# A change to a kernel

A Trainium2 kernel in Tile. Each change is traced through the code before it is run; then its result is given, and at the end why.

## The inputs

The reference program's inputs, by name, type and shape:

~~~text
x: float32 [64, 256, 256]
adj: int32 [64, 256, 256]
L0_gnn_W1: float32 [256, 256]
L0_gnn_a1: float32 [512, 1]
L0_gnn_W2: float32 [256, 256]
L0_gnn_a2: float32 [512, 1]
L0_gnn_w_ff1: float32 [256, 1024]
L0_gnn_b_ff1: float32 [1024]
L0_gnn_w_ff2: float32 [1024, 256]
L0_gnn_b_ff2: float32 [256]
L0_gnn_g_ln1: float32 [256]
L0_gnn_b_ln1: float32 [256]
L0_gnn_g_ln2: float32 [256]
L0_gnn_b_ln2: float32 [256]
L1_gnn_Wq: float32 [256, 256]
L1_gnn_bq: float32 [256]
L1_gnn_Wk: float32 [256, 256]
L1_gnn_bk: float32 [256]
L1_gnn_Wv: float32 [4, 256, 256]
L1_gnn_bv: float32 [4, 256]
L1_gnn_Wo: float32 [256, 256]
L1_gnn_bo: float32 [256]
L1_gnn_W1: float32 [256, 1024]
L1_gnn_b1: float32 [1024]
L1_gnn_W2: float32 [1024, 256]
L1_gnn_b2: float32 [256]
L1_gnn_g1: float32 [256]
L1_gnn_beta1: float32 [256]
L1_gnn_g2: float32 [256]
L1_gnn_beta2: float32 [256]
~~~

## The kernel

This version passes the check below. Parts that the changes do not touch are left out, as marked.

~~~python
import math
from contextlib import ExitStack
from itertools import chain
import concourse.bass as bass
import concourse.tile as tile
from concourse import mybir
from concourse.masks import make_identity
from concourse._compat import with_exitstack
F32 = mybir.dt.float32
I32 = mybir.dt.int32
U8 = mybir.dt.uint8
U32 = mybir.dt.uint32
AF = mybir.ActivationFunctionType
ALU = mybir.AluOpType
AX = mybir.AxisListType
P = 128
NEG = -9000000000000000.0
ALPHA = 0.2
EPS = 1e-5
SAFE = 1e25
STEEP = 30.0
# ... lines 22 to 28 stand in the diff
    nc = tc.nc
    B, N, D = out.shape
    NPAIR = B // 2
    KC = D // P
    FF = t["L0_gnn_w_ff1"].shape[1]
    NF = FF // P
    R = t["L1_gnn_Wv"].shape[0]
    H = 8
    DH = D // H
    HQ = P // DH
    SCALE = 1.0 / math.sqrt(DH)
    assert N == 256 and D == 256 and R == 4
    const = ctx.enter_context(tc.tile_pool(name="const", bufs=1))
    io = ctx.enter_context(tc.tile_pool(name="io", bufs=1))
    ident = const.tile([P, P], F32, name="ident")
    make_identity(nc, ident)
    shift = const.tile([P, 1], F32, name="shift")
    nc.vector.memset(shift, -SHIFT)
    mhalf = const.tile([P, 4], F32, name="mhalf")
    nc.vector.memset(mhalf, -0.5)
    ones = const.tile([P, DH], F32, name="ones")
    nc.vector.memset(ones, 1.0)
    reach = const.tile([P, NPAIR, 2 * KC], F32, name="reach")
    most = const.tile([P, NPAIR, 4], F32, name="most")
    steep = const.tile([P, NPAIR, 2], F32, name="steep")
    rises = [const.tile([P, 2, 32], F32, name=f"rise{n}") for n in range(2)]
    for rise in rises:
        nc.vector.memset(rise, 0.0)
    def weights(name, pool=const):
        w = t[name]
        kc, m = w.shape[0] // P, w.shape[1]
        s = pool.tile([P, kc, m], F32, name="w_" + name)
        nc.sync.dma_start(s, w.rearrange("(c p) m -> p c m", p=P))
        return s
# ... lines 63 to 67 left out
    def column(name):
        s = const.tile([P, t[name].shape[1]], F32, name="c_" + name)
        nc.sync.dma_start(s, t[name])
        return s
    w12 = const.tile([P, KC, D + 4], F32, name="w12")
    with tc.tile_pool(name="setup", bufs=1) as setup, \
            tc.tile_pool(name="psetup", bufs=2, space=bass.MemoryType.PSUM) as psetup:
        w1T, a2 = weights("L0_gnn_W1T", setup), on_all("L0_gnn_a2", 2 * D, setup)
# ... lines 76 to 89 left out
            nc.vector.tensor_copy(w12[:, m], pw[:, :D + 4])
    work = ctx.enter_context(tc.tile_pool(name="work", bufs=1))
    small = ctx.enter_context(tc.tile_pool(name="small", bufs=4))
    scratch = ctx.enter_context(tc.tile_pool(name="scratch", bufs=4, space=bass.MemoryType.DRAM))
    psum = ctx.enter_context(tc.tile_pool(name="psum", bufs=8, space=bass.MemoryType.PSUM))
    def bank():
        return psum.tile([P, 512], F32, name="ps")
    engines = {"tensor": mybir.EngineType.PE, "vector": mybir.EngineType.DVE, "scalar": mybir.EngineType.Activation,
               "gpsimd": mybir.EngineType.Pool, "sync": mybir.EngineType.SP}
    clock = dict(START)
# ... lines 100 to 106 stand in the diff
            self.time, self.then = None, []
    def happens(event, time):
        event.time = time
        for piece in event.then:
            piece["missing"] -= 1
            piece["ready"] = max(piece["ready"], time)
            if not piece["missing"]:
                waiting[piece["engine"]].append(piece)
    def put(engine, us, emit, *events, rank=1, lag=0.15, kb=0, function=None, needs=None, frees=(), event=None):
        piece = {"engine": engine, "us": us, "emit": emit, "rank": rank, "lag": lag, "kb": kb, "function": function,
                 "needs": needs, "frees": frees, "event": event or Event(), "ready": 0.0, "missing": 0}
        for e in events:
            if e.time is None:
                piece["missing"] += 1
                e.then.append(piece)
            else:
                piece["ready"] = max(piece["ready"], e.time)
        if not piece["missing"]:
            waiting[engine].append(piece)
        return piece["event"]
    def frees_at(time, names):
        for name in names:
            free[name].append(time)
    def begins(ready, needs, count=1):
        if needs:
            if len(free[needs]) < count:
                return None
            ready = max(ready, sorted(free[needs])[count - 1])
        return ready
    def takes(needs, count=1):
        for _ in range(count if needs else 0):
            free[needs].remove(min(free[needs]))
    def at_time(us):
        event = Event()
        event.time = us
        return event
    def took(us):
        clock["tensor"] += us
        return at_time(clock["tensor"] + 0.15)
# ... lines 146 to 155 left out
    def run(besides, ways, together):
        going, ways = [[besides, *next(besides)]], iter(ways)
        together += 1
        while True:
            while len(going) < together and (way := next(ways, None)) is not None:
                going.append([way, *next(way)])
            first = []
# ... lines 163 to 167 left out
            for n, (way, events, name, banks, *more) in enumerate(going):
                if alone.get(name) in (None, way) and all(e.time is not None for e in events):
                    at = begins(max([e.time for e in events], default=0.0), "bank" if banks else None, banks)
                    for needs in more:
                        at = None if at is None else begins(at, needs)
# ... lines 173 to 182 left out
            if engine == "tensor":
# ... lines 184 to 189 left out
                for needs in g[4:]:
                    takes(needs)
                step = next(g[0], None)
                if step is None:
                    together -= g[0] is besides
                    going.remove(g)
                else:
                    g[1:] = step
            else:
                piece = waiting[engine].pop(min(able, key=lambda n: (waiting[engine][n]["rank"], waiting[engine][n]["ready"])))
                takes(piece["needs"])
                if piece["function"] and piece["function"] != table[0]:
                    table[0] = piece["function"]
                    clock[engine] += 1.3
                piece["emit"]()
                clock[engine] += piece["us"]
                end = clock[engine] + piece["lag"]
                if piece["kb"]:
                    moved[0] = max(moved[0], clock[engine]) + piece["kb"] / 380.0
                    end = moved[0] + piece["lag"]
                frees_at(end, piece["frees"])
                happens(piece["event"], end)
            keep_order()
    def done_with(name):
        del alone[name]
    def of_graph(b):
        return slice(2 * b, 2 * b + 2)
    def load(pair, at=None):
        to, rows = {}, slice(2 * pair, 2 * pair + 2)
        def xT():
# ... lines 220 to 226 stand in the diff
            nc.sync.dma_start(to["x"], t["x"][rows].rearrange("b (c p) d -> p (b c) d", p=P))
# ... lines 228 to 234 stand in the diff
        rise = rises[layer]
        ratio, at_home = small.tile([P, 4], F32, name="ratio"), {}
        of_kind = rise.rearrange("p j (n s) -> p n j s", n=4)[:, :, :, 0]
        def largest():
            nc.vector.tensor_reduce(steep[:, pair, layer:layer + 1], y[:, :, at:at + 2], axis=AX.XY, op=ALU.max,
                                    apply_absolute_value=True)
        def exps():
            e1 = y[:, :, at].rearrange("p (b j) -> p b j", b=2)
            nc.scalar.activation(of_kind[:, 0::2], e1, AF.Exp, bias=shift[:, 0:1])
            nc.scalar.activation(of_kind[:, 1::2], e1, AF.Exp, bias=shift[:, 0:1], scale=ALPHA)
            nc.scalar.activation(ratio, y[:, :, at + 1], AF.Exp, scale=ALPHA - 1.0)
        put("vector", 0.15, largest, *there, rank=3)
        there = put("scalar", 0.6, exps, *there, rank=0, function="exp")
        if pair < HURRIED:
            yield [there], None, 4, "rows"
            at_home["rows"] = rows = work.tile([P, 8, 4, 32], F32, name="rows")
            copied = []
            for n in range(4):
# ... lines 253 to 255 left out
                def copy(n=n, p=p):
                    nc.scalar.activation(rows[:, :, n], p[:, :N].rearrange("p (q c) -> p q c", q=8), AF.Copy)
                copied.append(put("scalar", 0.33, copy, took(0.3), rank=0, frees=["bank"]))
            return at_home, ratio, copied
        def turn():
            at_home["blocks"] = small.tile([P, 2, 32], F32, name="blocks", bufs=2)
# ... lines 262 to 265 left out
        def spread():
            at_home["rows"] = rows = work.tile([P, 8, 4, 32], F32, name="rows")
            nc.sync.dma_start(rows.rearrange("p q n c -> p (q n c)"),
                              at_home["row"].rearrange("j q c -> (j q c)").partition_broadcast(P))
        there = put("vector", 0.2, turn, there, rank=0)
        there = put("sync", 0.4, store, there, rank=0, lag=1.6, kb=4)
        return at_home, ratio, [put("sync", 0.4, spread, there, rank=0, lag=2.0, kb=512, needs="rows")]
    def gat_weights(y, at, at_home, ratio, there, to, empty, b):
        of = {}
        def weigh(j):
            k = 2 * b + j
            if j == 0:
                of["e"] = work.tile([P, 2, N], F32, name="e", bufs=2)
                of["sums"], of["rs"] = small.tile([P, 2], F32, name="sums"), small.tile([P, 2], F32, name="rs")
# ... lines 280 to 286 stand in the diff
        def scale():
            for j in range(2):
                k = 2 * b + j
                nc.scalar.activation(y[:, k, :at], y[:, k, :at], AF.Copy, scale=of["rs"][:, j:j + 1])
        there = put("vector", 0.9, lambda: weigh(0), *there, rank=0, needs="e")
        there = put("vector", 1.0, lambda: weigh(1), there, rank=0, frees=["rows"] * b)
        return of, put("scalar", 0.85, scale, there, rank=0)
    def gat_layers(pair, to, loads):
# ... lines 295 to 307 stand in the diff
                k, ps = 2 * b + j, bank()
                for c in range(KC):
                    nc.tensor.matmul(ps[:, :D + 4], lhsT=to["xT"][:, c, k * P:(k + 1) * P], rhs=w12[:, c],
                                     start=c == 0, stop=c == KC - 1)
                there.append(evacuated(y, k, D + 4, ps))
            if b == 0:
                yield [], None, 2
        frees_at(clock["tensor"], ["xT"] * (pair > 0))
        at_home, ratio, there = yield from addends(y, there, D + 2, 0, pair)
        e = [gat_weights(y, D + 2, at_home, ratio, [emptied, *there], to, empty, b) for b in range(2)]
        there = []
        for b in range(2):
            yield [e[b][1], *([] if b or not pair else [through_gat[pair - 1]])], None, 2
            if b == 0:
                z = work.tile([P, 4, D + 4], F32, name="xw", bufs=2)
            for i in range(2):
# ... lines 324 to 327 left out
                there.append(evacuated(z, 2 * b + i, D + 2, ps))
            frees_at(clock["tensor"], ["e"])
        done_with("gat")
        at_home, ratio, there = yield from addends(z, there, D, 1, pair)
        e = [gat_weights(z, D, at_home, ratio, there, to, empty, b) for b in range(2)]
        normal = {}
        for b in range(2):
            yield [e[b][1]], None, 1
            ps = bank()
            for i in range(2):
                for j in range(2):
                    nc.tensor.matmul(ps[:, i * D:(i + 1) * D], lhsT=e[b][0]["e"][:, j, i * P:(i + 1) * P],
                                     rhs=z[:, 2 * b + j, :D], start=j == 0, stop=j == 1)
            there = took(1.73)
            frees_at(there.time, ["e"])
            added = add_rows(to["x"], ps, b, there, loads[2])
            transposed(to["x"], layernorm(to["x"], ln[0], b, added, biased[0]), normal, b, pair, 0)
        happens(through_gat[pair], clock["tensor"])
# ... lines 346 to 352 stand in the diff
        rows = [r[:, 2 * b + j, :] for j in range(2)]
        def statistics():
            nonlocal st, mv, rstd
            st, mv = small.tile([P, 2, 6], F32, name="st"), small.tile([P, 2, 2], F32, name="mv")
            rstd = small.tile([P, 2], F32, name="rstd")
# ... lines 358 to 373 stand in the diff
        if hurried(pair, stage):
            to[b] = ready
            return
        blocks = home = None
        def turn():
            nonlocal blocks
            blocks = work.tile([P, 8, 2, 32], F32, name="yb", bufs=2)
            nc.vector.transpose(blocks, y[:, of_graph(b), :].rearrange("p k (g i) -> p g k i", g=8))
        def store():
            nonlocal home
            home = scratch.tile([P, 512], F32, name="home")
            nc.sync.dma_start(home, blocks.rearrange("p g k i -> p (g k i)"))
        def gather():
            if b == 0:
                to["yT"] = work.tile([P, 2, 4, KC * 64], F32, name="yT", bufs=3)
            for q in range(4):
                nc.sync.dma_start(to["yT"][32 * q:32 * q + 32, b],
                                  home[:, 128 * q:128 * q + 128].rearrange("(a j) n -> j a n", a=4))
        there = put("vector", 0.65, turn, ready, needs="yb")
        there = put("sync", 0.4, store, there, lag=1.3, kb=256, frees=["yb"])
        to[b] = put("sync", 1.75, gather, there, *([to[0]] if b else []), lag=1.7, kb=64, needs=None if b else "yT")
    def transposed_on_tensor(y, to):
        for b in range(2):
            if b == 0:
                yield [to[b]], None, 1, "yT"
                to["yT"] = work.tile([P, 2, 4, KC * 64], F32, name="yT", bufs=3)
# ... lines 400 to 402 left out
            for c in range(KC):
                for j in range(2):
                    for q in range(4):
                        at = q * 64 + c * 32
                        nc.tensor.matmul(p[32 * q:32 * q + 32, c * N + j * P:c * N + (j + 1) * P],
                                         lhsT=y[:, 2 * b + j, at:at + 32], rhs=ident, start=True, stop=True)
            def copy(b=b, p=p):
                nc.scalar.activation(to["yT"][:, b].rearrange("p a (ck i) -> p ck a i", i=32),
                                     p.rearrange("p (ck a i) -> p ck a i", a=4, i=32), AF.Copy)
            to[b] = put("scalar", 0.55, copy, took(0.75), frees=["bank"])
# ... lines 413 to 447 stand in the diff
        done_with("ff")
    def values(v, b, jc, yT):
        ps = bank()
        for c in range(KC):
            nc.tensor.matmul(ps, lhsT=yT[:, b, c, jc * P:(jc + 1) * P], rhs=wv[:, c].rearrange("p r m -> p (r m)"),
                             start=c == 0, stop=c == KC - 1)
        return put("vector", 0.6, lambda: nc.vector.tensor_tensor(v[:, jc], ps, bv, ALU.add), took(1.76), relieved[1],
                   rank=0, frees=["bank"])
    def projected(to, c, yT, w, bias, scale):
        ps = bank()
        for d in range(KC):
# ... lines 459 to 465 stand in the diff
        def in_one_piece(b):
            nonlocal yT
            if b == 0:
                yT = work.tile([P, 2, KC, N], F32, name="yTa")
            nc.scalar.activation(yT[:, b].rearrange("p c (k a i) -> p (c k) a i", k=2, a=4),
# ... lines 471 to 477 stand in the diff
        def scores(n):
            b, c = divmod(n, KC)
            ps = [bank() for _ in range(HQ)]
            for jc in range(2):
                at = b * N + jc * P
                for o in range(HQ):
                    rows = slice(o * DH, (o + 1) * DH)
# ... lines 485 to 491 stand in the diff
            def mask(o):
                m[n][o] = work.tile([P, 512], F32, name="m", bufs=2 * HQ)
                nc.vector.tensor_tensor(m[n][o], a[n][o], adj, ALU.mult)
            def halves(o):
                h[n][o] = work.tile([P, N], F32, name="h", bufs=2 * HQ)
                nc.vector.tensor_tensor(h[n][o], a[n][o][:, :N], a[n][o][:, N:], ALU.add)
            there = [put("scalar", 0.52, lambda o=o: weight(o), there, rank=0, function="exp", needs="a", frees=["bank"])
                     for o in range(HQ)]
            masked.append([put("vector", 0.61, lambda o=o: mask(o), there[o], rank=0, needs="m") for o in range(HQ)] +
                          [put("vector", 0.36, lambda o=o: halves(o), there[o], rank=0, needs="h") for o in range(HQ)])
        def products(n):
            b, c = divmod(n, KC)
            po = bank()
            for r, e in enumerate((a[n], m[n])):
                for jc in range(2):
                    for o in range(HQ):
                        at = r * D + (c * HQ + o) * DH
                        nc.tensor.matmul(po[o * DH:(o + 1) * DH, :N], lhsT=v[b][:, jc, at:at + DH],
                                         rhs=e[o][:, jc * N:(jc + 1) * N], start=r == jc == 0, stop=r == jc == 1)
            for o in range(HQ):
                nc.tensor.matmul(po[o * DH:(o + 1) * DH, N:], lhsT=ones, rhs=h[n][o], start=True, stop=True)
            there = took(2.2)
            frees_at(there.time, ["a", "m", "h"] * HQ)
            s, to = work.tile([P, N], F32, name="s", bufs=2), oT[:, c, b * N:(b + 1) * N]
            def check():
                nc.vector.scalar_tensor_tensor(s, po[:, N:], 1.0, s, op0=ALU.mult, op1=ALU.add,
                                               accum_out=reach[:, pair, n:n + 1])
            there = put("vector", 1.68, lambda: nc.vector.reciprocal(s, po[:, N:]), there, rank=0)
            there = put("vector", 0.36, lambda: nc.vector.tensor_tensor(to, po[:, :N], s, ALU.mult), there, rank=0)
            put("vector", 0.45, check, there, frees=["bank"])
            return there
        def into_rows(b):
            ps = bank()
            for j in range(2):
                k = 2 * b + j
                for c in range(KC):
                    nc.tensor.matmul(ps[:, j * D:(j + 1) * D], lhsT=oT[:, c, k * P:(k + 1) * P], rhs=wo[:, c, :],
                                     start=c == 0, stop=c == KC - 1)
            transposed(y, layernorm(y, ln[2], b, add_rows(y, ps, b, took(1.74)), biased[2]), normal, b, pair, 2)
        ready = [[projected(qT, 0, yT, wq, bqs, SCALE)], []]
        yield [], None, 1
        ready[0].append(projected(kT, 0, yT, wk, bk, 1.0))
        yield [], None, 1
        valued = [values(v[0], 0, 0, yT)]
# ... lines 536 to 538 left out
        ready[1].append(projected(qT, 1, yT, wq, bqs, SCALE))
        yield [], None, 1
        ready[1].append(projected(kT, 1, yT, wk, bk, 1.0))
        yield [], None, 1
        valued.append(values(v[0], 0, 1, yT))
        yield ready[1], None, HQ
        scores(1)
        divided = []
        for n in (0, 2):
            yield [*masked[n], *masked[n + 1], *valued[:2 + n]], None, 2
            divided += [products(n), products(n + 1)]
            if n == 0:
                for jc in range(2):
                    yield [], None, 1
                    valued.append(values(v[1], 1, jc, yT))
                frees_at(clock["tensor"], ["yTa"])
# ... lines 555 to 561 stand in the diff
        done_with("attention")
    def layernorm_weights(g, beta, more=None):
        if more:
            passing = work.tile([P, 512], F32, name="ff", bufs=NF)[:, :D]
            v = t[more]
# ... lines 567 to 576 stand in the diff
    wv = const.tile([P, KC, 2, D], F32, name="wv")
    for c in range(KC):
        nc.sync.dma_start(wv[:, c], t["L1_gnn_Wvp"][:2, c * P:(c + 1) * P, :].rearrange("r p m -> p r m"))
    bq, bk, bv = column("L1_gnn_bq"), column("L1_gnn_bk"), on_all("L1_gnn_bv", 2 * D)
    bqs = const.tile([P, KC], F32, name="bqs")
    wo = weights("L1_gnn_Wo")
    ln.append(layernorm_weights("L1_gnn_g1", "L1_gnn_beta1", "L1_gnn_b2"))
    ff1 = (weights("L1_gnn_W1p"), column("L1_gnn_b1"), weights("L1_gnn_W2"))
    ln.append(layernorm_weights("L1_gnn_g2", "L1_gnn_beta2"))
    biased = [put("vector", 0.4, lambda gbm=gbm: nc.vector.tensor_tensor(gbm[1], gbm[1], gbm[2][0], ALU.add), landed[name])
              for gbm, name in zip(ln, ("ln0", "attention", "attention"))]
    differences = [put("vector", 0.4, lambda v=v: nc.vector.tensor_tensor(v[:, 1], v[:, 1], v[:, 0], ALU.subtract),
                       landed["attention"]) for v in (wv[:, 0], wv[:, 1], bv.rearrange("p (r m) -> p r m", r=2))]
# ... lines 590 to 602 stand in the diff
            nc.tensor.matmul(p, lhsT=more[1][:, c:c + 1].to_broadcast([P, P]),
                             rhs=wv[:, c].rearrange("p r m -> p (r m)"), start=c == 0, stop=c == KC - 1)
# ... lines 605 to 623 stand in the diff
            normal[0], normal[1], rank=2, lag=1.8, kb=512, frees=["x"])
    run(reliefs(), (whole_way(pair) for pair in range(NPAIR)), 3)
# ... lines 626 to 632 stand in the diff
    nc.tensor.matmul(total[:1, :len(ranges)], lhsT=ones[:, :1], rhs=count, start=True, stop=True)
    all_of_them = const.tile([1, 1], F32, name="all_of_them")
    nc.vector.tensor_reduce(all_of_them, total[:1, :len(ranges)], axis=AX.X, op=ALU.add)
    nc.vector.tensor_scalar(flag, all_of_them, P * sum(w for _, w, _ in ranges) - 0.5, None, ALU.is_lt)
@with_exitstack
def any_inputs(ctx: ExitStack, tc: tile.TileContext, t: dict, out: bass.AP):
    nc = tc.nc
    B, N, D = out.shape
    NPAIR = B // 2
    KC = D // P
    FF = t["L0_gnn_w_ff1"].shape[1]
    NF = FF // P
    R = t["L1_gnn_Wv"].shape[0]
    H = 8
    DH = D // H
    HQ = P // DH
    SCALE = 1.0 / math.sqrt(DH)
    assert N == 256 and D == 256 and R == 4
    const = ctx.enter_context(tc.tile_pool(name="const", bufs=1))
    io = ctx.enter_context(tc.tile_pool(name="io", bufs=1))
    def load(pair):
        rows = bass.ds(2 * pair, 2)
        xT = io.tile([P, KC, 512], F32, name="xT")
        nc.sync.dma_start(xT, t["xT"][bass.ds(pair, 1)].rearrange("a (c p) b n -> p (a c) (b n)", p=P))
        adjT = io.tile([P, 4, N], I32, name="adjT")
        nc.sync.dma_start(adjT, t["adjT"][rows].rearrange("b (c p) n -> p (b c) n", p=P))
        x = io.tile([P, 4, D], F32, name="x")
        nc.sync.dma_start(x, t["x"][rows].rearrange("b (c p) d -> p (b c) d", p=P))
        return xT, adjT, x
# ... lines 662 to 666 left out
    mhalf = const.tile([P, 4], F32, name="mhalf")
    nc.vector.memset(mhalf, -0.5)
    def weights(name):
        w = t[name]
        kc, m = w.shape[0] // P, w.shape[1]
        s = const.tile([P, kc, m], F32, name="w_" + name)
        nc.sync.dma_start(s, w.rearrange("(c p) m -> p c m", p=P))
        return s
# ... lines 675 to 679 left out
    def column(name):
        s = const.tile([P, t[name].shape[1]], F32, name="c_" + name)
        nc.sync.dma_start(s, t[name])
        return s
# ... lines 684 to 697 left out
    with tc.tile_pool(name="setup", bufs=1) as setup:
        gat1 = gat_weights("L0_gnn_W1", "L0_gnn_a1", setup)
        gat2 = gat_weights("L0_gnn_W2", "L0_gnn_a2", setup)
    ln = [tuple(on_all(n, D) for n in names) for names in (
        ("L0_gnn_g_ln1", "L0_gnn_b_ln1"), ("L0_gnn_g_ln2", "L0_gnn_b_ln2"),
        ("L1_gnn_g1", "L1_gnn_beta1"), ("L1_gnn_g2", "L1_gnn_beta2"))]
    ff0 = (weights("L0_gnn_w_ff1"), column("L0_gnn_b_ff1"), weights("L0_gnn_w_ff2"), on_all("L0_gnn_b_ff2", D))
    wq, wk, wo = weights("L1_gnn_Wq"), weights("L1_gnn_Wk"), weights("L1_gnn_Wo")
# ... lines 706 to 708 left out
    bq, bk = column("L1_gnn_bq"), column("L1_gnn_bk")
# ... lines 710 to 712 left out
    ff1 = (weights("L1_gnn_W1"), column("L1_gnn_b1"), weights("L1_gnn_W2"), on_all("L1_gnn_b2", D))
    work = ctx.enter_context(tc.tile_pool(name="work", bufs=1))
    small = ctx.enter_context(tc.tile_pool(name="small", bufs=4))
    psum = ctx.enter_context(tc.tile_pool(name="psum", bufs=8, space=bass.MemoryType.PSUM))
    def bank():
        return psum.tile([P, 512], F32, name="ps")
    def gat_attention(aT, gw, masked):
        w, wide, wa2 = gw
        p1 = bank()
        for c in range(KC):
            nc.tensor.matmul(p1, lhsT=wide[:, c, :], rhs=aT[:, c, :], start=c == 0, stop=c == KC - 1)
        p2 = bank()
# ... lines 725 to 740 left out
        sums = small.tile([P, 4], F32, name="sums")
# ... lines 742 to 759 left out
    def layernorm(r, gb):
        g, b = gb
        st = small.tile([P, 4, 6], F32, name="st")
        mv = small.tile([P, 4, 2], F32, name="mv")
# ... lines 764 to 766 left out
        rstd = small.tile([P, 4], F32, name="rstd")
# ... lines 768 to 775 left out
    def transposed(y, name):
        yT = work.tile([P, KC, 512], F32, name=name)
# ... lines 778 to 783 left out
    def rows_tile():
        return work.tile([P, 4, D], F32, name="y", bufs=4)
# ... lines 786 to 792 left out
    def feed_forward(y, w, func):
        w1, b1, w2, b2 = w
        yT = transposed(y, "yT")
# ... lines 796 to 798 left out
        for m in range(NF):
            p1 = bank()
# ... lines 801 to 803 left out
            h = work.tile([P, 512], F32, name="ff", bufs=NF)
# ... lines 805 to 809 left out
        for b in range(2):
            p2 = bank()
# ... lines 812 to 819 left out
    def head_softmax(b, h, qT, kT):
        c, o = divmod(h, HQ)
        rows = slice(o * DH, (o + 1) * DH)
        ps = bank()
        for ic in range(2):
            at = b * N + ic * P
# ... lines 826 to 829 left out
        sums = small.tile([P, 2], F32, name="hsum")
# ... lines 831 to 840 left out
    def head_masked(b, a, adjT):
# ... lines 842 to 845 left out
        of = adjT[:, 2 * b:2 * b + 2, :].rearrange("p k n -> p (k n)")
# ... lines 847 to 852 left out
    def values(b, yT):
        v = work.tile([P, 2, R * D], F32, name="v")
        for jc in range(2):
            at = b * N + jc * P
# ... lines 857 to 867 left out
        for w, bias, scale, name in ((wq, bqs, SCALE, "qT"), (wk, bk, 1.0, "kT")):
# ... lines 869 to 877 left out
    def relational_attention(y, adjT):
        yT = transposed(y, "yTa")
        add_to_all(y, bo)
        qT, kT = queries_and_keys(yT)
        oT = work.tile([P, KC, 512], F32, name="oT")
        heads = [(b, h) for b in range(2) for h in range(H)]
        v, ms, due, last = values(0, yT), [], [], None
        def products(b, q, r, v, ms, po):
            for jc in range(2):
                for o in range(HQ):
                    at = r * D + (q * HQ + o) * DH
# ... lines 889 to 893 left out
        for n in range(len(heads) + 1 + R):
# ... lines 895 to 900 left out
            if last:
                b, h, a, _ = last
# ... lines 903 to 925 left out
    rows, attended = {}, {}
    def gat_layers(pair):
        xT, adjT, x = loaded[pair]
        masked = work.tile([P, 4 * N], U8, name="masked")
# ... lines 930 to 951 left out
        rows[pair] = r
    def then_ff(pair):
        yield from layernorm(rows[pair], ln[0])
        rows[pair] = yield from feed_forward(rows[pair], ff0, AF.Relu)
        yield from layernorm(rows[pair], ln[1])
    def attention(pair):
        attended[pair] = yield from relational_attention(rows[pair], loaded[pair][1])
# ... lines 959 to 967 left out
        for _ in chain(gat_layers(0), then_ff(0), attention(0), then_out(0, i)):
            pass
def program(tc: tile.TileContext, t: dict, out: bass.AP):
    nc = tc.nc
    with tc.tile_pool(name="verdict", bufs=1) as verdict:
# ... lines 973 to 979 left out
def kernel(**inputs):
# ... lines 981 to 983 left out
    x, adj = np.asarray(inputs["x"]), np.asarray(inputs["adj"])
    B, N, D = x.shape
# ... lines 986 to 1006 left out
~~~

## The check

Each version is built for the chip and then run in the instruction-level simulator with its race detector on. The run must end, and the outputs must be finite and agree with the reference within bounds. A version can fail by a data race, a semaphore race, a deadlock, NaN or inf, wrong values, a read of memory that it has not written, or a refusal by the build. The simulator fills memory that was never written with NaN and refuses most reads of bytes that still belong to an earlier tile. Tile gives a tile its slot at its first write; tiles of one tag take their slots in the order in which the code first writes them, while other ready work may be reordered; a deadlock over slots is found when the kernel is built.

## Change 1, to the kernel above

~~~diff
--- before.py
+++ after.py
@@ -22,7 +22,7 @@
 SHIFT = 40.0
 EVEN = 1e-37
 HURRIED = 2
-SLACK = 1.5
+SLACK = 0.5
 START = {"tensor": 12.0, "vector": 11.0, "scalar": 12.0, "gpsimd": 0.0, "sync": 40.0}
 @with_exitstack
 def two_layers(ctx: ExitStack, tc: tile.TileContext, t: dict, out: bass.AP, flag: bass.AP):
@@ -100,7 +100,7 @@
     waiting = {engine: [] for engine in engines if engine != "tensor"}
     alone = {}
     free = {name: [0.0] * n for name, n in (("bank", 8), ("a", 2 * HQ), ("m", 2 * HQ), ("h", 2 * HQ), ("yb", 2), ("yT", 3), ("yTa", 1),
-                                             ("xT", 1), ("rows", 1), ("e", 2), ("adjT", 3), ("x", 4))}
+                                             ("xT", 1), ("rows", 1), ("e", 2), ("adjT", 1), ("adj", 3), ("sums", 1), ("x", 4))}
     table, moved = [None], [START["sync"]]
     class Event:
         def __init__(self):
@@ -220,7 +220,11 @@
             to["xT"] = io.tile([P, KC, 512], F32, name="xT")
             nc.sync.dma_start(to["xT"], t["xT"][pair].rearrange("(c p) b n -> p c (b n)", p=P))
         def adjT():
-            to["adjT"] = io.tile([P, 4, N], I32, name="adjT", bufs=3)
+            if pair == 1:
+                to["adjT"] = work.tile([P, 2, 2 * D], F32, name="v", bufs=2).bitcast(I32).rearrange(
+                    "p b (c n) -> p (b c) n", c=2)
+            else:
+                to["adjT"] = io.tile([P, 4, N], I32, name="adjT")
             nc.sync.dma_start(to["adjT"], t["adjT"][rows].rearrange("b (c p) n -> p (b c) n", p=P))
         def x():
             to["x"] = io.tile([P, 4, D], F32, name="x", bufs=4)
@@ -228,7 +232,7 @@
         if at is None:
             return to, [put("sync", 0.45, emit, rank=3, lag=2.3, kb=512, needs=emit.__name__) for emit in (xT, adjT, x)]
         for emit in (xT, adjT, x):
-            takes(emit.__name__, free[emit.__name__] != [])
+            takes(emit.__name__, pair == 0 or emit is x)
             emit()
         return to, [at_time(at)] * 3
     def addends(y, there, at, layer, pair):
@@ -280,7 +284,7 @@
             e, sums, rs, rows = of["e"], of["sums"], of["rs"], at_home["rows"]
             nc.vector.scalar_tensor_tensor(e[:, j].rearrange("p (q c) -> p q c", q=8), rows[:, :, 2 * b + 1],
                                            ratio[:, k:k + 1], rows[:, :, 2 * b], op0=ALU.mult, op1=ALU.max)
-            nc.vector.scalar_tensor_tensor(e[:, j], to["adjT"][:, k], empty[:, k:k + 1], e[:, j],
+            nc.vector.scalar_tensor_tensor(e[:, j], to["adj"][:, k], empty[:, k:k + 1], e[:, j],
                                            op0=ALU.max, op1=ALU.min, accum_out=sums[:, j:j + 1])
             if j == 1:
                 nc.vector.reciprocal(rs, sums)
@@ -295,13 +299,16 @@
         yield loads[:1], "gat", 2
         empty = small.tile([P, 4], F32, name="empty")
         y = work.tile([P, 4, D + 4], F32, name="xw", bufs=2)
+        def small_adj():
+            to["adj"] = io.tile([P, 4, N], U8, name="adj", bufs=3)
+            nc.scalar.activation(to["adj"], to["adjT"], AF.Copy)
         def largest():
             nc.vector.tensor_reduce(most[:, pair], to["adjT"].bitcast(U32), axis=AX.X, op=ALU.max)
             nc.vector.tensor_scalar(empty, most[:, pair], 0.0, EVEN, ALU.is_le, ALU.mult)
         def evacuated(to, k, wide, ps):
             return put("scalar", 0.33, lambda: nc.scalar.activation(to[:, k, :wide], ps[:, :wide], AF.Copy),
                        took(0.88), frees=["bank"])
-        emptied = put("vector", 1.35, largest, loads[1], rank=2)
+        emptied = put("vector", 1.35, largest, put("scalar", 1.2, small_adj, loads[1], needs="adj"), rank=2, frees=["adjT"] * (pair != 1))
         there = []
         for b in range(2):
             for j in range(2):
@@ -346,7 +353,7 @@
         return normal
     def add_rows(y, p, b, *events):
         rows = y[:, of_graph(b), :].rearrange("p k d -> p (k d)")
-        return put("vector", 0.6, lambda: nc.vector.tensor_tensor(rows, p, rows, ALU.add), *events, frees=["bank"])
+        return put("vector", 0.65, lambda: nc.vector.tensor_tensor(rows, p, rows, ALU.add), *events, frees=["bank"])
     def layernorm(r, gb, b, *events):
         g, beta, _ = gb
         st = mv = rstd = None
@@ -358,16 +365,18 @@
             for j in range(2):
                 nc.vector.bn_stats(st[:, j, :], rows[j])
                 nc.vector.bn_aggr(mv[:, j, :], st[:, j, :])
-            nc.vector.tensor_scalar(rstd, mv[:, :, 1], EPS, None, ALU.add)
+        def root():
+            nc.gpsimd.tensor_scalar(rstd, mv[:, :, 1], EPS, None, ALU.add)
+            nc.gpsimd.tensor_tensor(rstd, rstd, mhalf[:, :2], ALU.pow)
         def centre():
             for j in range(2):
                 nc.vector.scalar_tensor_tensor(rows[j], rows[j], mv[:, j, 0:1], g, op0=ALU.subtract, op1=ALU.mult)
         def scale():
             for j in range(2):
                 nc.vector.scalar_tensor_tensor(rows[j], rows[j], rstd[:, j:j + 1], beta, op0=ALU.mult, op1=ALU.add)
-        there = put("vector", 1.15, statistics, *events)
-        power = put("gpsimd", 0.8, lambda: nc.gpsimd.tensor_tensor(rstd, rstd, mhalf[:, :2], ALU.pow), there)
-        return put("vector", 0.8, scale, power, put("vector", 0.8, centre, there))
+        there = put("vector", 1.18, statistics, *events)
+        power = put("gpsimd", 1.3, root, there)
+        return put("vector", 0.95, scale, power, put("vector", 0.95, centre, there))
     def hurried(pair, stage):
         return (pair, stage) in ((0, 0), (1, 0), (NPAIR - 2, 2), (NPAIR - 1, 1), (NPAIR - 1, 2))
     def transposed(y, ready, to, b, pair, stage):
@@ -413,35 +422,117 @@
     def feed_forward(y, normal, w, func, relieved, gb, pair, stage):
         w1, b1, w2 = w
         onwards = stage == 0
+        kind = "gelu" if func == AF.Gelu else None
+        half, by_blocks = NF // 2, stage == 0
+        sums = B = p2 = None
+        def block(c, k):
+            return normal["yT"].rearrange("p b a (c k i) -> p c k (b a) i", c=KC, k=2)[:, c, k]
+        def first_sum():
+            nonlocal sums, B
+            sums = work.tile([P, 3, N], F32, name="sums_yT")
+            B = [[block(c, k) for k in range(2)] for c in range(KC)]
+            in_blocks = [sums[:, n].rearrange("p (a i) -> p a i", i=32) for n in range(3)]
+            nc.vector.tensor_tensor(in_blocks[0], B[0][1], B[0][0], ALU.subtract)
+            return in_blocks
+        def other_sums(n):
+            t1, t2, t4 = (sums[:, n].rearrange("p (a i) -> p a i", i=32) for n in range(3))
+            to, a, b = ((t2, B[1][1], t1), (B[0][1], B[1][1], B[0][1]), (t4, B[1][0], t2))[n]
+            nc.vector.tensor_tensor(to, a, b, ALU.subtract)
         if hurried(pair, stage):
             yield from transposed_on_tensor(y, normal)
-        f, evacuated = [], []
-        for m in range(NF):
-            if m == 0:
-                yield [normal[0], normal[1]], "ff", 1
-                yT = [normal["yT"].rearrange("p b a (c k i) -> p c k (b a) i", c=KC, k=2)[:, c] for c in range(KC)]
-            else:
-                yield [], None, 1
+        if by_blocks:
+            summed = [put("vector", 0.42, first_sum, normal[0], normal[1], rank=0, needs="sums")]
+            for n in range(3):
+                summed.append(put("vector", 0.42, lambda n=n: other_sums(n), summed[-1], rank=0))
+        f, evacuated = [None] * NF, [None] * NF
+        of = [dict() for _ in range(half)]
+        def product(to, n, t, rhs, first=False):
+            nc.tensor.matmul(to, lhsT=w1[:, n, t * P:(t + 1) * P], rhs=rhs, start=first, stop=True, skip_group_check=True)
+            return took(0.43)
+        def evacuate(to, p, *events):
+            return put("scalar", 0.36, lambda: nc.scalar.activation(to, p, AF.Copy), *events, rank=-1)
+        def accumulate(to, p, *events, frees=()):
+            return put("vector", 0.42, lambda: nc.vector.tensor_tensor(to, p, to, ALU.add), *events, rank=-1, frees=frees)
+        def activate(to, p, m, us, *events, frees=()):
+            return put("scalar", us, lambda: nc.scalar.activation(to, p, func, bias=b1[:, m:m + 1]), *events, relieved,
+                       rank=0, function=kind, frees=frees)
+        def begin(t):
+            q = of[t]
+            yield [normal[0], normal[1], summed[0], relieved] if t == 0 else [], "ff" if t == 0 else None, 2 if t % 2 == 0 else 1
+            f[t] = work.tile([P, 512], F32, name="ff", bufs=NF)
+            f[t + half] = work.tile([P, 512], F32, name="ff", bufs=NF)
+            xz = bank()
+            q["x"], q["z"] = xz[:, :N], xz[:, N:]
+            q["w"] = of[t - 1]["w"] if t % 2 else bank()
+            q["u1"] = evacuate(f[t][:, :N], q["x"], product(q["x"], 0, t, B[0][0], True))
+            there = product(q["w"][:, t % 2 * N:t % 2 * N + N], 1, t, B[1][0], t % 2 == 0)
+            q["c11"] = accumulate(f[t][:, :N], q["w"][:, t % 2 * N:t % 2 * N + N], q["u1"], there, frees=["bank"] * (t % 2))
+            product(q["z"], 2, t, sums[:, 0])
+        def sixth(t):
+            q = of[t]
+            yield [q["u1"], summed[1]], None, 0
+            q["u2"] = evacuate(f[t][:, N:], q["x"], product(q["x"], 3, t, sums[:, 1]))
+        def seventh(t):
+            q = of[t]
+            yield [q["u2"], summed[2]], None, 0
+            q["u3"] = evacuate(f[t + half][:, N:], q["x"], product(q["x"], 4, t, B[0][1]))
+            q["c22"] = accumulate(f[t + half][:, N:], q["z"], q["u3"])
+        def fourth(t):
+            q = of[t]
+            yield [q["u3"], summed[3]], None, 0
+            q["c21"] = activate(f[t + half][:, :N], q["x"], t + half, 0.36, product(q["x"], 6, t, sums[:, 2]))
+        def third(t):
+            q = of[t]
+            yield [q["c22"]], None, 0
+            c12 = accumulate(f[t][:, N:], q["z"], q["u2"], product(q["z"], 5, t, B[1][1]))
+            put("vector", 0.0, lambda: None, c12, q["c21"], rank=-1, lag=0.0, frees=["bank"])
+            evacuated[t + half] = activate(f[t + half][:, N:], f[t + half][:, N:], t + half, 0.36, q["c22"], q["c21"])
+            evacuated[t] = activate(f[t], f[t], t, 0.6, q["c11"], c12)
+        def second(b, j, part, banks=0):
+            nonlocal p2
+            yield [evacuated[m] for m in part], None, banks
+            if banks:
+                p2 = bank()
+            for m in part:
+                nc.tensor.matmul(p2[:, j * D:(j + 1) * D], lhsT=f[m][:, (2 * j + b) * P:(2 * j + b + 1) * P],
+                                 rhs=w2[:, m, :], start=banks > 0 and m == part[0], stop=j == 1 and m == NF - 1)
+            return took(0.43 * len(part))
+        def whole(m):
+            yield [normal[0], normal[1]] if m == 0 else [], "ff" if m == 0 else None, 1
             p1 = bank()
             for c in range(KC):
-                nc.tensor.matmul(p1, lhsT=w1[:, c, m * P:(m + 1) * P], rhs=yT[c],
-                                 start=c == 0, stop=c == KC - 1)
-            f.append(work.tile([P, 512], F32, name="ff", bufs=NF))
-            there = put("scalar", 0.6, lambda m=m, p1=p1: nc.scalar.activation(f[m], p1, func, bias=b1[:, m:m + 1]),
-                        took(1.72), relieved, function="gelu" if func == AF.Gelu else None, frees=["bank"])
-            evacuated.append(there)
-        frees_at(clock["tensor"], ["yT"])
+                rhs = normal["yT"].rearrange("p b a (c k i) -> p c k (b a) i", c=KC, k=2)[:, c]
+                nc.tensor.matmul(p1, lhsT=w1[:, c, m * P:(m + 1) * P], rhs=rhs, start=c == 0, stop=c == KC - 1)
+            f[m] = work.tile([P, 512], F32, name="ff", bufs=NF)
+            evacuated[m] = activate(f[m], p1, m, 0.6, took(1.72), frees=["bank"])
+        def first_by_blocks():
+            for t in range(half):
+                yield from begin(t)
+                if t > 1:
+                    yield from fourth(t - 2)
+                    yield from third(t - 2)
+                if t:
+                    yield from seventh(t - 1)
+                yield from sixth(t)
+            for step in (lambda: second(0, 0, (0, half), 1), lambda: second(0, 1, (0, half)),
+                         lambda: fourth(half - 2), lambda: third(half - 2), lambda: seventh(half - 1),
+                         lambda: second(0, 0, (1, half + 1)), lambda: second(0, 1, (1, half + 1)),
+                         lambda: fourth(half - 1), lambda: third(half - 1)):
+                yield from step()
+            frees_at(clock["tensor"], ["yT", "sums"])
+        low, up = range(half), range(half, NF)
+        parts = [[], [(0, low, 1), (0, up), (1, low), (1, up)]]
+        if by_blocks:
+            yield from first_by_blocks()
+            parts[0] = [(j, (m, m + half)) for m in (2, 3) for j in range(2)]
+        else:
+            for m in range(NF):
+                yield from whole(m)
+            frees_at(clock["tensor"], ["yT"])
+            parts[0] = [(0, range(NF - 2), 1), (0, range(NF - 2, NF)), (1, low), (1, up)]
         for b in range(2):
-            for j in range(2):
-                k, split = 2 * b + j, NF // 2 if b or j else NF - 2
-                for part in (range(split), range(split, NF)):
-                    yield evacuated[part[0]:part[-1] + 1] if k == 0 else [], None, j == 0 and part[0] == 0
-                    if j == 0 and part[0] == 0:
-                        p2 = bank()
-                    for m in part:
-                        nc.tensor.matmul(p2[:, j * D:(j + 1) * D], lhsT=f[m][:, (2 * j + b) * P:(2 * j + b + 1) * P],
-                                         rhs=w2[:, m, :], start=m == 0, stop=m == NF - 1)
-                    there = took(0.43 * len(part))
+            for part in parts[b]:
+                there = yield from second(b, *part)
             normal[b] = layernorm(y, gb, b, add_rows(y, p2, b, there), *([biased[1]] if onwards else []))
             if onwards:
                 transposed(y, normal[b], normal, b, pair, 1)
@@ -459,7 +550,7 @@
             nc.tensor.matmul(ps, lhsT=w[:, d, c * P:(c + 1) * P], rhs=yT[:, :, d, :], start=d == 0, stop=d == KC - 1)
         return put("scalar", 0.6, lambda: nc.scalar.activation(
             to[:, c, :], ps, AF.Identity, bias=bias[:, c:c + 1], scale=scale), took(1.72), relieved[1], frees=["bank"])
-    def attention(y, normal, pair, adjT):
+    def attention(y, normal, pair, all_adj):
         if hurried(pair, 1):
             yield from transposed_on_tensor(y, normal)
         yT = None
@@ -471,7 +562,8 @@
                                  normal["yT"][:, b].rearrange("p a (ck i) -> p ck a i", i=32), AF.Copy)
         there = put("scalar", 0.55, lambda: in_one_piece(0), normal[0], needs="yTa")
         yield [put("scalar", 0.55, lambda: in_one_piece(1), there, normal[1], frees=["yT"])], "attention", 1
-        qT, kT, oT = (work.tile([P, KC, 512], F32, name=n) for n in ("qT", "kT", "oT"))
+        qT, kT = (work.tile([P, KC, 512], F32, name=n) for n in ("qT", "kT"))
+        oT = qT
         v = [work.tile([P, 2, 2 * D], F32, name="v", bufs=2) for _ in range(2)]
         a, m, h = ([[None] * HQ for _ in range(4)] for _ in range(3))
         masked = []
@@ -485,7 +577,7 @@
                     nc.tensor.matmul(ps[o][:, jc * N:(jc + 1) * N], lhsT=kT[rows, c, at:at + P],
                                      rhs=qT[rows, c, b * N:(b + 1) * N], start=True, stop=True)
             there = took(1.08)
-            adj = adjT[:, of_graph(b), :].rearrange("p k n -> p (k n)")
+            adj = all_adj[:, of_graph(b), :].rearrange("p k n -> p (k n)")
             def weight(o):
                 a[n][o] = work.tile([P, 512], F32, name="a", bufs=2 * HQ)
                 nc.scalar.activation(a[n][o], ps[o], AF.Exp)
@@ -555,7 +647,7 @@
                 for later in (2, 3):
                     yield [], None, HQ
                     scores(later)
-        frees_at(masked[3][-1].time, ["adjT"])
+        frees_at(masked[3][-1].time, ["adj"])
         for b in range(2):
             yield divided[2 * b:2 * b + 2], None, 1
             into_rows(b)
@@ -567,10 +659,21 @@
             nc.sync.dma_start(passing, bass.AP(tensor=v.tensor, offset=v.offset, ap=[[0, P], [1, D]]))
             more = passing, column(more + "c")
         return on_all(g, D), on_all(beta, D), more
+    def first_weights(name):
+        s = const.tile([P, 7, FF // 2], F32, name="w_" + name)
+        for c, at in ((0, (0, 2)), (1, (1, 6))):
+            for half, n in enumerate(at):
+                nc.sync.dma_start(s[:, n], t[name][c * P:(c + 1) * P, half * FF // 2:(half + 1) * FF // 2])
+        return s
+    def block_sums(w, there):
+        for to, a, b, op in ((4, 0, 2, ALU.subtract), (2, 2, 6, ALU.add), (3, 2, 0, ALU.subtract), (5, 1, 3, ALU.subtract)):
+            there = put("vector", 0.65, lambda to=to, a=a, b=b, op=op: nc.vector.tensor_tensor(w[:, to], w[:, a], w[:, b], op),
+                        there, rank=0)
+        return there
     landed = {name: at_time(us) for name, us in (("ln0", 14.0), ("ff0", 23.0), ("attention", 38.0), ("ff1", 45.0))}
     loaded = {0: load(0, 11.0)}
     ln = [layernorm_weights("L0_gnn_g_ln1", "L0_gnn_b_ln1", "L0_gnn_b_ff2")]
-    ff0 = (weights("L0_gnn_w_ff1p"), column("L0_gnn_b_ff1"), weights("L0_gnn_w_ff2"))
+    ff0 = (first_weights("L0_gnn_w_ff1p"), column("L0_gnn_b_ff1"), weights("L0_gnn_w_ff2"))
     loaded[1] = load(1, 26.0)
     ln.append(layernorm_weights("L0_gnn_g_ln2", "L0_gnn_b_ln2", "L1_gnn_bo"))
     wq, wk = weights("L1_gnn_Wqp"), weights("L1_gnn_Wkp")
@@ -590,13 +693,19 @@
     relieved, through_gat = [Event() for _ in range(3)], [Event() for _ in range(NPAIR)]
     def relieve(bias, w, more):
         p = bank()
-        of = w.shape[-1] // P
+        of = bias.shape[-1]
         for m in range(of):
             for c in range(KC):
-                nc.tensor.matmul(p[:, m:m + 1], lhsT=w[:, c, m * P:(m + 1) * P], rhs=more[1][:, c:c + 1],
+                nc.tensor.matmul(p[:, m:m + 1], lhsT=w(c, m), rhs=more[1][:, c:c + 1],
                                  start=c == 0, stop=c == KC - 1)
         return put("vector", 0.15, lambda: nc.vector.tensor_tensor(bias, bias, p[:, :of], ALU.subtract),
                    took(of * 0.22), frees=["bank"])
+    def relieve_first(w, more, event):
+        def block(c, m):
+            half, at = divmod(m * P, FF // 2)
+            return w[0][:, ((0, 1), (2, 6))[half][c], at:at + P]
+        there = relieve(w[1], block, more)
+        put("vector", 0.0, lambda: None, block_sums(w[0], there), event=event)
     def relieve_values(more):
         p = bank()
         for c in range(KC):
@@ -605,19 +714,20 @@
         return put("vector", 0.7, lambda: nc.vector.tensor_tensor(bv, bv, p, ALU.subtract), took(1.72), frees=["bank"])
     def reliefs():
         yield [landed["ff0"]], None, 1
-        put("vector", 0.0, lambda: None, relieve(ff0[1], ff0[0], ln[0][2]), event=relieved[0])
+        relieve_first(ff0, ln[0][2], relieved[0])
         yield [landed["attention"], *differences], None, 3
-        there = [relieve(bq, wq, ln[1][2]), relieve(bk, wk, ln[1][2]), relieve_values(ln[1][2])]
+        there = [relieve(v, lambda c, m, w=w: w[:, c, m * P:(m + 1) * P], ln[1][2]) for v, w in ((bq, wq), (bk, wk))]
+        there.append(relieve_values(ln[1][2]))
         put("vector", 0.15, lambda: nc.vector.tensor_scalar(bqs, bq, SCALE, None, ALU.mult), *there, event=relieved[1])
         yield [landed["ff1"]], None, 1
-        put("vector", 0.0, lambda: None, relieve(ff1[1], ff1[0], ln[2][2]), event=relieved[2])
+        put("vector", 0.0, lambda: None, relieve(ff1[1], lambda c, m: ff1[0][:, c, m * P:(m + 1) * P], ln[2][2]), event=relieved[2])
     def whole_way(pair):
         to, loads = loaded.pop(pair)
         if pair + 1 < NPAIR and pair + 1 not in loaded:
             loaded[pair + 1] = load(pair + 1)
         normal = yield from gat_layers(pair, to, loads)
         yield from feed_forward(to["x"], normal, ff0, AF.Relu, relieved[0], ln[1], pair, 0)
-        yield from attention(to["x"], normal, pair, to["adjT"])
+        yield from attention(to["x"], normal, pair, to["adj"])
         yield from feed_forward(to["x"], normal, ff1, AF.Gelu, relieved[2], ln[3], pair, 2)
         put("sync", 0.4, lambda: nc.sync.dma_start(
             out[2 * pair:2 * pair + 2].rearrange("b (c p) d -> p (b c) d", p=P), to["x"]),
@@ -626,7 +736,7 @@
     ranges = ((reach, NPAIR * 4, N * SAFE), (most, NPAIR * 4, 1.0), (steep, NPAIR * 2, STEEP))
     count = const.tile([P, len(ranges)], F32, name="count")
     for n, (found, width, most_allowed) in enumerate(ranges):
-        kept = const.tile([P, width], F32, name=f"kept{n}")
+        kept = work.tile([P, N], F32, name="s", bufs=2)[:, :width]
         nc.vector.tensor_scalar(kept, found.rearrange("p a b -> p (a b)"), most_allowed, None, ALU.is_le,
                                 ALU.add, accum_out=count[:, n:n + 1])
     total = bank()
~~~

### Trace

1. Hunks in order.
   - `SLACK` changes in a constant read only by left-out scheduling lines.
   - `free`: `adjT` goes 3→1; `adj` (3) and `sums` (1) are new.
   - `load`: pair 1's `adjT` lives in a `work` tile named `v`; `takes` changes its condition.
   - `weigh`, `gat_layers`, `attention`, `whole_way`: a U8 copy `to["adj"]` replaces the I32 adjacency.
   - `layernorm`: the EPS add moves to gpsimd.
   - `feed_forward`: stage 0 becomes a seven-product block multiply with `sums_yT`; stage 2 keeps whole products, but the second product's start/stop flags change.
   - `oT = qT`.
   - `first_weights`, `block_sums`, `relieve*`: a seven-block weight tile.
   - `kept` moves to tag `s`.

2. Model slots for `adjT`. Pair 0 takes the one slot at load, and `frees=["adjT"] * (pair != 1)` gives it back. Pair 1 takes none (`pair == 0 or emit is x`) and frees none. Pair 2 takes pair 0's slot. For `xT`, pair 0 takes, pair 1 does not, and `["xT"] * (pair > 0)` first frees at pair 1. The counts balance.

3. Shape of the borrowed tile: `[P, 2, 512]` F32 is 4096 bytes per partition. After the bitcast and `c=2` it is `[P, 4, 256]` I32, also 4096. The DMA writes all of it. It becomes pair 1's adjacency before any `v` tile of pair 0 is written.

4. Can the `v` slots lock? Slot order is adjT(1), v[0] of pair 0, v[1] of pair 0. The last waits for adjT(1)'s readers, `small_adj` and `largest` of pair 1. Those need only `loads[1]` (26 us) and an `adj` slot, of which there are three. They do not depend on pair 0's attention. `values(v[1], ...)` comes after gat, feed-forward and the first products of pair 0. No cycle appears from the printed dependences.

5. Is `to["adj"]` written before use? `emptied` depends on `small_adj`, and both `gat_weights` calls get `emptied` or run after it. `whole_way` evaluates `to["adj"]` after `gat_layers` ends. Values 0 and 1 are exact in U8. Other values still reach `most`, because `largest` reads the I32 tile. The Trainium skill's ScalarE page says it computes in FP32, so 0 and 1 survive the copy. `adj` is freed after `masked[3]`.

6. `root`: both operands, `mv[:, :, 1]` and `mhalf`, are in SBUF, legal for gpsimd. The second instruction reads `rstd` on the partitions the first wrote, so each core reads its own 16 partitions. Tile orders the pair, and `scale` waits on `power`. `rstd` is now first written there, before `scale` reads it.

7. Weight blocks. `at` gives s0 = A11, s2 = A21 (contraction 0), s1 = A12, s6 = A22 (contraction 1). `block_sums` in order: s4 = A11−A21; s2 = A21+A22 = S1; s3 = S1−A11 = S2; s5 = A12−S2. s4 uses s2 before it is overwritten, and s3 uses it after, as needed. `relieve_first` takes blocks `((0, 1), (2, 6))` and `block_sums` is queued behind its event, so the bias sees the raw A21.

8. Input sums. `first_sum`: T1 = B12−B11. n=0: T2 = B22−T1. n=1: B12 becomes T3 = B22−B12; the old B12 has no later reader. n=2: B21−T2 = −T4. The four are chained through `summed[-1]`.

9. Trip t=0. x = A11·B11, copied to `f[0][:, :N]`; w = A12·B21 is added: C11. z = S1·T1. `sixth`: x += S2·T2, copied to `f[0][:, N:]`. `seventh`: x += s4·T3, copied to `f[4][:, N:]`, then += z: C22. `fourth`: x += A22·(−T4) = C21. `third`: z += s5·B22, added to `f[0][:, N:]`: C12. All four results match the seven-product scheme. Columns: k=0 holds the first 256, and `(2 * j + b) * P` picks k=j, as the whole product does.

10. Are intermediate values read before being overwritten? Each step yields on the prior read's event: `q["u1"]`, `q["u2"]`, `q["u3"]`, `q["c22"]`. The event gets its time only after `piece["emit"]()`, so the read precedes the next matmul in program order, and Tile orders the write after it.

11. Bits. x at t=0 has `start=True`, which per the Trainium skill's PSUM page clears the bits of the whole bank; z's first product then finds its bits clear and overwrites. The later x and z products accumulate. The w bank starts at even t; at t=1 it writes the other half with no start, onto clear bits. No second start hits a live half. The vector and scalar copies do not change bits.

12. `second`: for b=0, `start` holds only at the call with `banks=1`, m=0, j=0. The j=1 columns have clear bits and overwrite on m=0, while m=4 adds. Parts are (0,4),(1,5) in `first_by_blocks`, then (2,6),(3,7): every m once per j, and `stop` falls at j=1, m=7. Stage 2: j=0 gets 0–5 and 6–7, j=1 gets 0–3 and 4–7, with one start and one stop in the bank. Does a group check object to an unstarted half without `skip_group_check`? One start covers the entire zero region and one stop ends it; the check's code is not printed.

13. Late order: t=1 runs seventh(0); t=2 fourth(0), third(0), seventh(1); t=3 fourth(1), third(1), seventh(2). `evacuated` 0, 4, 1, 5 exist before the first `second` calls; third(2) precedes (2,6) and third(3) precedes (3,7). No None event is yielded.

14. Banks. At t=2: xz0 and xz1 are held, two more taken. w is freed at odd t, xz by the null piece after c12 and c21. About four or five with p2. Attention's and gat's evacuations do not need feed-forward to advance, so no bank circle is seen.

15. `oT = qT`: products(n) write `[:, c, b*N:(b+1)*N]`, the columns only scores(n) read, and they depend on `masked[n]`. scores(2) and (3) read the other 256 columns. Both `projected(qT, ...)` calls are earlier. The next pair's qT waits for `into_rows`.

16. Space: with NF = 8, since `m in (2, 3)` ends at half 4: adjT −8192, adj +3072, sums +3072, weights 14336−8192 = +6144, oT −4096. Net 0; `kept` shrinks it further. `kept` is `[:, :width]` of a 256-wide `s`; three pass through two slots in sequence.

17. Weighing. No fault was met. The riskiest new access is the reuse of bank x across four products with reads between, closed by `yield [q["u1"], summed[1]], None, 0` and its siblings; next is the `v` loan in step 4. Residual doubt lies in the unseen group check and left-out scheduling lines. The forecast is that the version passes.

Verdict before the run: it passes the check (chance of passing: 77 in 100).

### Result

The version passed the check. It also gave the right result on a Trainium2 chip.

## Why change 1 passed

A near version was refused by the build:

~~~text
ValueError: I-420: Engine Pool is invalid for TensorScalarPtr instruction. Must be DVE. A scalar_tensor_tensor runs only on the Vector engine (DVE), and the compiler refuses the program. Use nc.vector.scalar_tensor_tensor
  line 1081, in program: two_layers(tc, t, out, flag)
  line 732, in two_layers: run(reliefs(), (whole_way(pair) for pair in range(NPAIR)), 3)
  line 204, in run: piece["emit"]()
  line 375, in <lambda>: power = put("gpsimd", 0.8, lambda: nc.gpsimd.scalar_tensor_tensor(rstd, mv[:, :, 1], EPS, mhalf[:, :2], op0=ALU.add, op1=ALU.pow), there)
~~~

From that version to this one (the hunks that bear on the fault; 5 others are left out):

~~~diff
--- before.py
+++ after.py
@@ -366,4 +366,7 @@
                 nc.vector.bn_stats(st[:, j, :], rows[j])
                 nc.vector.bn_aggr(mv[:, j, :], st[:, j, :])
+        def root():
+            nc.gpsimd.tensor_scalar(rstd, mv[:, :, 1], EPS, None, ALU.add)
+            nc.gpsimd.tensor_tensor(rstd, rstd, mhalf[:, :2], ALU.pow)
         def centre():
             for j in range(2):
@@ -373,5 +376,5 @@
                 nc.vector.scalar_tensor_tensor(rows[j], rows[j], rstd[:, j:j + 1], beta, op0=ALU.mult, op1=ALU.add)
         there = put("vector", 1.18, statistics, *events)
-        power = put("gpsimd", 0.8, lambda: nc.gpsimd.scalar_tensor_tensor(rstd, mv[:, :, 1], EPS, mhalf[:, :2], op0=ALU.add, op1=ALU.pow), there)
+        power = put("gpsimd", 1.3, root, there)
         return put("vector", 0.95, scale, power, put("vector", 0.95, centre, there))
     def hurried(pair, stage):
~~~

The build's rule about which engine may run which instruction is where this change could most easily have broken. The rule comes from the message: "A scalar_tensor_tensor runs only on the Vector engine (DVE)". The near version put the whole inverse root into one Pool instruction, `nc.gpsimd.scalar_tensor_tensor(rstd, mv[:, :, 1], EPS, mhalf[:, :2], op0=ALU.add, op1=ALU.pow)`, and the build refused it when `piece["emit"]()` ran that lambda.

This version keeps the work on Pool but splits it in `root`: `nc.gpsimd.tensor_scalar(rstd, mv[:, :, 1], EPS, None, ALU.add)`, then `nc.gpsimd.tensor_tensor(rstd, rstd, mhalf[:, :2], ALU.pow)`. The build took both. Both instructions use the same partitions, so each Q7 core reads back only what it wrote itself. All operands are SBUF tiles.

The block product also holds by the code. x gathers A11·B11, S2·T2, (A11−A21)·T3 and A22·(B21−T2), and each partial sum is read before the next product: `yield [q["u1"], summed[1]], None, 0` and its siblings. In the bank that x shares with z only the first product has `start`; by the PSUM page it clears the whole bank's bits, so the other half's first write overwrites. The printed hunks of the near diff do not touch the block product, and its message does not test it.

The trace in hindsight. Steps 7 to 11 carried the forecast by closing the arithmetic and the bank bits; the recount agrees.
Step 6 asked whether operands are in SBUF, but not whether Pool accepts the instruction. That rule refused the near version.
Step 4 is false in "Those need only `loads[1]` (26 us) and an `adj` slot": the `put` stands after `yield loads[:1], "gat", 2`, so pair 1 also needs its xT load, the gat turn and two banks. Its absence of a lock rested on the emission order, set partly in left-out lines; the pass settles it for this build.
Step 12 left the group check open; the pass settles it for these flags.
Step 16's net 0 recounts correctly with NF = 8.

To carry over. When work on Pool is fused or split, check that the engine accepts each instruction, not only where its operands lie: here `scalar_tensor_tensor` was refused on Pool, while `tensor_scalar` followed by `tensor_tensor` built.
